# A change to a kernel

A Trainium2 kernel in raw Bass. Each change is traced through the code before it is run; then its result is given, and at the end why.

## The inputs

From the reference program:

~~~python
kernel_name = 'mk_macaron_d2_jaxref_r8_340bd6'
~~~

The reference program's inputs, by name, type and shape:

~~~text
L0_attn_x: float32 [2, 512, 256]
L0_attn_W_in: float32 [1024, 256]
L0_attn_conv_w: float32 [512, 4]
L0_attn_conv_b: float32 [512]
L0_attn_W_x: float32 [160, 512]
L0_attn_W_dt: float32 [512, 128]
L0_attn_b_dt: float32 [512]
L0_attn_A_log: float32 [512, 16]
L0_attn_Dp: float32 [512]
L0_attn_W_out: float32 [256, 512]
L0_ffn_W1: float32 [1024, 256]
L0_ffn_W2: float32 [256, 1024]
L0_ffn_W3: float32 [1024, 256]
L1_attn_Wq: float32 [256, 256]
L1_attn_bq: float32 [256]
L1_attn_Wk: float32 [256, 256]
L1_attn_bk: float32 [256]
L1_attn_Wv: float32 [256, 256]
L1_attn_bv: float32 [256]
L1_attn_Wo: float32 [256, 256]
L1_attn_bo: float32 [256]
L1_ffn_gate_w: float32 [8, 256]
L1_ffn_w1: float32 [8, 256, 176]
L1_ffn_w2: float32 [8, 176, 256]
L1_ffn_w3: float32 [8, 256, 176]
L1_ffn_sw1: float32 [256, 176]
L1_ffn_sw2: float32 [176, 256]
L1_ffn_sw3: float32 [256, 176]
~~~

## The kernel

This version passes the check below. Parts that the changes do not touch are left out, as marked.

~~~python
import concourse.bass as bass
from concourse import mybir
from contextlib import ExitStack
import numpy as np
F32 = mybir.dt.float32
BF16 = mybir.dt.bfloat16
ALU = mybir.AluOpType
ACT = mybir.ActivationFunctionType
AX = mybir.AxisListType
P = 128
NB, T, D = 2, 512, 256
TC, DC = T // P, D // P
FH = 1024
FM = FH // P
DI, DS, DTR, DCONV = 512, 16, 128, 4
EC = DI // P
NE, EH = 8, 176
RC = NE * EH // P
MH = (NE + 1) * EH
MM = -(-MH // P)
LAST_ROWS = MH - (MM - 1) * P
MOE_ORDER = list(range(RC, MM)) + list(range(RC))
NH, HD = 16, 16
SLOTS = 6
Q_RUNS = ((0, 3), (1, 2), (2, 1))
POS_ROW = SLOTS * HD
MAX_ROW = POS_ROW + 12
STACK = MAX_ROW + 3
# ... lines 29 to 34 stand in the diff
HH = NH // HALVES
COMB_AT = 768
VEC_ROWS = 3 * (DI // P) + 3 * DC
MOE_LOADS, COL_LOADS = 9, 2
FFN0, MAMBA, FFN1, MOE0, ATTN, MOE1 = range(6)
CF = {"ident": (0, 128), "hadamard": (128, 256), "lower": (256, 320)}
CF_COLS = 320
CB = {"ident": (0, 128), "mask_q": (128, 256), "mask_k": (256, 384), "pick": (384, 416),
      "expert": (416, 416 + RC * P), "zero": (416 + RC * P, 416 + RC * P + 512)}
CB_COLS = 416 + RC * P + 512
def build(nc, x, W_in, conv_w, conv_b, W_x, W_dt, b_dt, A_log, Dp, W_out, W1, W2, W3, Wq, bq, Wk, bk,
          Wv, bv, Wo, bo, gate_w, w1, w2, w3, sw1, sw2, sw3, const_f, const_b, aux_q, aux_k, out):
    ctx = ExitStack()
    with ctx:
        def sb(name, cols, dt=F32):
            return ctx.enter_context(nc.sbuf_tensor(name, [P, cols], dt))
        def sem(name):
            return ctx.enter_context(nc.semaphore(name))
        x_tok = sb("x_tok", NB * TC * D)
        xn_tok = sb("xn_tok", TC * D)
        xnT = sb("xnT", NB * DC * T)
        w1s, w3s = sb("w1s", DC * MH), sb("w3s", DC * MH)
        w2s = sb("w2s", MM * D)
        attn_w = sb("attn_w", 4 * DC * D)
        cf, cb = sb("cf", CF_COLS), sb("cb", CB_COLS, BF16)
        cols = sb("cols", 128)
        stats = sb("stats", 64)
        gated = sb("gated", 2 * T)
        route = sb("route", 1024)
        gateT = sb("gateT", DC * NE)
        sigT = sb("sigT", T)
# ... lines 66 to 71 left out
        PS = ctx.enter_context(nc.psum_tensor("PS", [P, 8 * 512], F32))
# ... lines 73 to 75 left out
        def bank(i, n=1):
            return PS[:, i * 512:(i + n) * 512]
# ... lines 78 to 87 left out
        c_convb, c_bdt, c_D = cols[:, 16:20], cols[:, 20:24], cols[:, 24:28]
        c_bq, c_bk, c_bv = cols[:, 28:30], cols[:, 30:32], cols[:, 32:34]
        minus_one = cols[:, 48:49]
        c_A = cols[:, 64:128]
        hid = R1
        xc, a = cut(R1, 0, EC * T)
        zs, a = cut(R1, a, EC * T)
        delta, a = cut(R1, a, EC * T)
        dtT, a = cut(R1, a, T)
        w2_raw, a = cut(R1, 0, DC * FH)
        w2_mix, a = cut(R1, a, DC * FH)
        w2_raw2, a = cut(R1, a, DC * FH)
        W1T, a = cut(R2, 0, DC * FH)
        W3T, a = cut(R2, a, DC * FH)
        W2T, a = cut(R2, a, FM * D)
        WinT, a = cut(R2, a, DC * 2 * DI)
        WxdT, a = cut(R2, a, EC * DTR)
        WxbT, a = cut(R2, a, EC * 96)
        WdtT, a = cut(R2, a, DI)
        WoutT, a = cut(R2, a, EC * D)
        q_stack, a = cut(R2, 0, NH * T, BF16)
        k_stack, a = cut(R2, a, NH * T, BF16)
        v_tok, a = cut(R2, a, TC * D)
        oT, a = cut(R2, a, DC * T)
        WqT, WkT, WvT, WoT = (attn_w[:, i * DC * D:(i + 1) * DC * D] for i in range(4))
        def part_of(parts, c, i):
            return parts[:, (c * 3 + i) * T:(c * 3 + i + 1) * T]
        raw = {}
        a = 0
        for name, n in (("W1", 2048), ("W3", 2048), ("Win", 2048), ("Wx", 512), ("Wxb", 512), ("Wdt", 512),
                        ("Wout", 1024), ("Wq", 512), ("Wk", 512), ("Wv", 512), ("Wo", 512), ("gate", 256), ("vec", 128)):
            raw[name], a = cut(R3, a, n)
        dx, a = cut(R3, 0, EC * T)
        dbx, a = cut(R3, a, 4 * 2 * T)
        hst, a = cut(R3, a, 2 * 2 * T)
        hc, a = cut(R3, a, 4 * 2 * T)
        sp_pos, sp_low = hc[:, 0:EC * T], hc[:, EC * T:2 * EC * T]
        c_bc, a = cut(R3, a, 2 * T)
        bc_stack, a = cut(R3, a, T, BF16)
        bc_rest, bc_hi, bc_mid = hst[:, 0:T], hst[:, T:3 * T // 2].bitcast(BF16), hst[:, 3 * T // 2:2 * T].bitcast(BF16)
        decay = (gated[:, :], route[:, :])
        q32, a = cut(R3, 0, DC * T)
        k32, a = cut(R3, a, DC * T)
        v32, a = cut(R3, a, DC * T)
        q_parts, a = cut(R3, a, 3 * DC * T, BF16)
        k_parts, a = cut(R3, a, 3 * DC * T, BF16)
        v_four, a = cut(R3, a, TC * 4 * 32)
        pT, a = cut(R3, a, 2 * PT_COLS)
        o_four, a = cut(R3, a, T)
        o_tok, a = cut(R3, a, TC * D)
        m_all, a = cut(R3, a, NH * TC)
        m_rest, a = cut(R3, a, NH * TC)
        m_parts, a = cut(R3, a, 3 * NH * TC, BF16)
        m_rows, a = cut(R3, a, HALVES * P, BF16)
        recip, a = cut(R3, a, 16)
        ld = {n: sem("ld_" + n) for n in ("x", "const", "W1", "W3", "W2", "Win", "Wx", "Wdt", "Wout", "attn",
                                          "cols", "gate", "vec", "moe", "bo", "aux")}
        prep_tr, prep_ev = sem("prep_tr"), [sem("prep_ev0"), sem("prep_ev1")]
        w2_mixed, w2_up, w2_ev, had_up, had_ev = (sem(n) for n in ("w2_mixed", "w2_up", "w2_ev", "had_up", "had_ev"))
        col_ready, a_ready = sem("col_ready"), sem("a_ready")
        var_ready, sd_ready = sem("var_ready"), sem("sd_ready")
        xn_done, xnT_tr, xnT_ev = sem("xn_done"), sem("xnT_tr"), sem("xnT_ev")
        down_done, resid_done = sem("down_done"), sem("resid_done")
        dve_chain = sem("dve_chain")
        stored = sem("stored")
        def stage_sems(stage, names):
            return {n: sem(f"s{stage}_{n}") for n in names}
        S = {}
        for st in (FFN0, FFN1):
            S[st] = stage_sems(st, ("up", "silu", "hid"))
        for st in (MOE0, MOE1):
# ... lines 159 to 165 stand in the diff
        def tap_at(b, c, tap):
            return b * len(TAPS) + (TAPS.index((c, tap)) + 1)
        S[ATTN] = stage_sems(ATTN, ("qkv", "cast", "rest", "v_ev", "vt", "vtok", "wroteq0", "wroteq1", "wrotek0",
                                    "wrotek1", "stacked0", "stacked1", "s1", "max", "mparts", "mt", "mrows", "mwrote0",
                                    "mwrote1", "mstacked0", "mstacked1", "s2", "p", "v4", "av", "o4", "ot", "otok",
                                    "oT_up", "oT", "rc"))
        CAST = {n: i + 1 for i, n in enumerate(("k32", "k_hi", "q_hi", "k_mid", "q_mid", "k_lo", "q_lo"))}
        REST = {n: i + 1 for i, n in enumerate(("q32", "k_1", "q_1", "k_2", "q_2"))}
        def cast_at(b, c, name):
            return b * (DC * len(CAST)) + (c * len(CAST) + CAST[name])
        def rest_at(b, c, name):
            return b * (DC * len(REST)) + (c * len(REST) + REST[name])
        HEADED = {"DVE": [resid_done, S[MAMBA]["mul"], S[MAMBA]["scan"], S[ATTN]["max"], S[ATTN]["otok"]]
                  + [S[st]["hid"] for st in (FFN0, FFN1, MOE0, MOE1)],
                  "ACT": [S[MAMBA]["cev"], S[ATTN]["p"], S[ATTN]["o4"]], "POOL": [S[MAMBA]["hc"]],
                  "PE": [S[MAMBA]["ys"], S[ATTN]["av"], S[ATTN]["ot"]]}
        def start_heads(eng, name):
            for h in HEADED[name]:
                eng.sem_inc(h, HEAD)
        def over_batches(eng, body, peeled=False):
            if peeled:
                body(0)
                body(1)
            else:
                with eng.Fori(0, NB) as b:
                    body(b)
        def add_softplus(eng, c, link, wait_for_log):
            pos, low, dt_, x_, o = (t[:, c * T:(c + 1) * T] for t in (sp_pos, sp_low, delta, xc, dx))
            link(eng.tensor_tensor(low, low, dt_, ALU.subtract))
            link(eng.tensor_tensor(low, pos, low, ALU.subtract))
            wait_for_log()
            link(eng.tensor_tensor(dt_, low, o, ALU.add))
            return eng.tensor_tensor(o, dt_, x_, ALU.mult)
        class TensorProgram:
            def __init__(self, pe):
                self.pe = pe
            def prepare(self):
                pe, n = self.pe, 0
                pe.wait_ge(ld["const"], 32)
                for name, groups in PREP:
                    pe.wait_ge(ld[PREP_LOAD[name]], PREP_COUNT[name])
                    for group in groups:
                        if n >= 2:
                            pe.wait_ge(prep_ev[n % 2], n // 2)
                        for at, width, src in group:
                            last = nc.tensor.transpose(bank(n % 2)[0:src.shape[1], at:at + width], src,
                                                       ident[0:width, 0:width])
                        last.then_inc(prep_tr, 1)
                        n += 1
                self.norm_transposes(1)
                for g in range(FM // 2):
                    pe.wait_ge(w2_mixed, 6)
                    if g >= 2:
                        pe.wait_ge(w2_ev, g - 1)
                    for j in range(2):
                        for k in range(DC):
                            src = w2_mix[:, k * FH + (2 * g + j) * P:k * FH + (2 * g + j + 1) * P]
                            last = nc.tensor.transpose(bank(2 + g % 2)[:, (2 * j + k) * P:(2 * j + k + 1) * P], src,
                                                       ident[:, :])
                    last.then_inc(w2_up, 1)
                for g in range(FM // 2):
# ... lines 227 to 231 left out
            def norm_transpose(self, k, ch):
# ... lines 233 to 235 left out
                for tc in range(TC):
                    last = nc.tensor.transpose(bank(7)[:, tc * P:(tc + 1) * P],
                                               xn_tok[:, tc * D + ch * P:tc * D + (ch + 1) * P], ident[:, :])
# ... lines 239 to 244 left out
            def down(self, it, chunks, bias=False):
                pe = self.pe
                pe.wait_ge(resid_done, HEAD + it)
                for tc in range(TC):
                    o = bank(5 + tc // 2)[:, (tc % 2) * D:(tc % 2 + 1) * D]
                    for i, (rows, lhs, rhs) in enumerate(chunks):
                        last = nc.tensor.matmul(o, lhs[0:rows, tc * P:(tc + 1) * P], rhs[0:rows, :],
                                                start=(i == 0), stop=(i == len(chunks) - 1 and not bias))
                    if bias:
# ... lines 254 to 270 left out
            def moe(self, st, b):
# ... lines 272 to 279 left out
                for p, m in enumerate(MOE_ORDER):
# ... lines 281 to 312 left out
            def mamba(self, b):
                pe, s, it = self.pe, S[MAMBA], 2 * MAMBA + b
                def project(o, w, stride, at, width):
                    for k in range(EC):
                        last = nc.tensor.matmul(o[0:width, :], w[:, k * stride + at:k * stride + at + width],
                                                xc[:, k * T:(k + 1) * T], start=(k == 0), stop=(k == EC - 1))
                    return last
                def steps(c):
                    nc.tensor.matmul(bank(2 + c), WdtT[:, c * P:(c + 1) * P], dtT, start=True, stop=True)\
                        .then_inc(s["dl"], 1)
                pe.wait_ge(xnT_ev, 2 * it + 2)
                for c in range(2 * EC):
                    if c == EC + 1:
                        pe.wait_ge(resid_done, HEAD + it)
                    for k in range(DC):
                        last = nc.tensor.matmul(bank(c), WinT[:, k * 2 * DI + c * P:k * 2 * DI + (c + 1) * P],
                                                self.input_rows(b, k), start=(k == 0), stop=(k == DC - 1))
                    last.then_inc(s["xp"] if c < EC else s["z"], 1)
                pe.wait_ge(s["xc"], b * EC + EC)
                project(bank(0), WxdT, DTR, 0, P).then_inc(s["dt"], 1)
                pe.wait_ge(s["dtT"], b + 1)
                steps(0)
                steps(1)
                pe.wait_ge(s["zs"], b * EC + EC)
                self.norm_transpose(it + 2, 0)
                project(bank(1), WxbT, 96, 0, 96).then_inc(s["bc"], 1)
                self.norm_transpose(it + 2, 1)
                steps(2)
                steps(3)
                def sums(half, j):
                    return bank(6 - 2 * half + j)
                def broadcast(half, n, u):
                    at = (b * 2 + half) * DS + n
                    pe.wait_ge(s["mul"], HEAD + at - 1)
                    nc.tensor.matmul(bank(u % 2), pick[0:96, bass.ds(n, 1)].broadcast_to([96, P]),
                                     bc_stack[0:96, :], start=True, stop=True).then_inc(s["B"], 1)
                    pe.wait_ge(s["cev"], HEAD + at - 1)
                    nc.tensor.matmul(bank(2 + u % 2), pick[0:96, bass.ds(n + DS, 1)].broadcast_to([96, P]),
                                     bc_stack[0:96, :], start=True, stop=True).then_inc(s["C"], 1)
                def add_state(half, n, slot, stop=False):
                    pe.wait_ge(s["hc"], HEAD + (b * 2 + half) * DS + n + 1)
                    for j in range(2):
                        last = nc.tensor.matmul(sums(half, j), ident[:, :],
                                                hc[:, slot * 2 * T + j * T:slot * 2 * T + (j + 1) * T],
# ... lines 357 to 365 stand in the diff
                        broadcast(half, u, u)
                        if half:
                            add_state(0, DS - 4 + u, u, stop=(u == 3))
                    with pe.Fori(1, DS // 4) as q:
                        for u in range(4):
                            broadcast(half, q * 4 + u, u)
                            add_state(half, q * 4 + u - 4, u)
                for u in range(4):
                    add_state(1, DS - 4 + u, u, stop=(u == 3))
                pe.wait_ge(s["yf"], b * 2 + 2)
                self.down(it, [(P, zs[:, c * T:(c + 1) * T], WoutT[:, c * D:(c + 1) * D]) for c in range(EC)])
            def attention(self, b):
                pe, s, it = self.pe, S[ATTN], 2 * ATTN + b
                pe.wait_ge(xnT_ev, 2 * it + 2)
                for n, (w, c) in enumerate(((WqT, 0), (WkT, 0), (WqT, 1), (WkT, 1), (WvT, 0), (WvT, 1))):
                    if n == 5:
                        pe.wait_ge(resid_done, HEAD + it)
                    for k in range(DC):
                        last = nc.tensor.matmul(bank(n), w[:, k * D + c * P:k * D + (c + 1) * P],
                                                self.input_rows(b, k), start=(k == 0), stop=(k == DC - 1))
                    last.then_inc(s["qkv"], 1)
                for c in range(DC):
                    self.norm_transpose(it + 2, c)
                    pe.wait_ge(s["v_ev"], b * DC + c + 1)
                    for tc in range(TC):
                        last = nc.tensor.transpose(bank(6 - 2 * c)[:, tc * P:(tc + 1) * P],
                                                   v32[:, c * T + tc * P:c * T + (tc + 1) * P], ident[:, :])
                    last.then_inc(s["vt"], 1)
                def scores_by_query(first, end, half, before):
                    with pe.Fori(first, end) as g:
                        for qc in range(TC):
# ... lines 397 to 483 left out
                self.down(it, [(P, oT[:, c * T:(c + 1) * T], WoT[:, c * D:(c + 1) * D]) for c in range(DC)], bias=True)
        class ScalarProgram:
            def __init__(self, act):
                self.act = act
            def prepare(self):
# ... lines 489 to 508 left out
                nc.scalar.mul(c_A, c_A, -1.0).then_inc(a_ready, 1)
# ... lines 510 to 537 left out
                    self.norm_sd(it + 2)
                nc.scalar.preload_act_table(ACT.Exp)
                act.wait_ge(s["score"], b + 1)
                nc.scalar.activation(sigT[0:NE, :], bank(7)[0:NE, :], ACT.Exp, scale=-1.0).then_inc(s["sig"], 1)
                nc.scalar.preload_act_table(ACT.Silu)
                for p in range(2):
                    self.gate(s, b, MM, p, p, True, LAST_ROWS if MOE_ORDER[p] == MM - 1 else P)
                act.wait_ge(s["combt"], b + 1)
                nc.scalar.activation(combT[0:3 * NE, :], bank(7)[0:3 * NE, :].bitcast(BF16)[:, 0:T], ACT.Copy)\
                    .then_inc(s["combT"], 1)
                with act.Fori(1, MM // 2) as q:
                    for p in range(2):
                        self.gate(s, b, MM, q * 2 + p, p, False)
                self.gate(s, b, MM, MM - 1, 0, False)
                if st == MOE0 or b == 0:
                    self.norm_evacuate(it + 2, 1 - b)
            def mamba(self, b):
                act, s, it = self.act, S[MAMBA], 2 * MAMBA + b
                act.wait_ge(col_ready, 1)
                nc.scalar.preload_act_table(ACT.Silu)
                def chunk(t, c):
                    return t[:, c * T:(c + 1) * T]
                for c in range(EC + 2):
                    if c < EC:
                        act.wait_ge(s["xp"], b * EC + c + 1)
                        nc.scalar.activation(chunk(xc, c), bank(c), ACT.Identity, bias=c_convb[:, c:c + 1],
                                             scale=c_convw[:, c * DCONV + 3:c * DCONV + 4]).then_inc(s["ini"], 1)
                    if c >= 2:
                        act.wait_ge(s["tap"], tap_at(b, c - 2, 0))
                        nc.scalar.activation(chunk(xc, c - 2), chunk(xc, c - 2), ACT.Silu).then_inc(s["xc"], 1)
                for c in range(EC):
# ... lines 569 to 591 stand in the diff
                act.wait_ge(a_ready, 2)
                def step(half, n, u):
                    at = (b * 2 + half) * DS + n
                    act.wait_ge(s["scan"], HEAD + at - 1)
                    for j in range(2):
                        c = 2 * half + j
                        last = nc.scalar.activation(decay[u % 2][:, j * T + 1:(j + 1) * T],
                                                    delta[:, c * T + 1:(c + 1) * T], ACT.Exp,
                                                    scale=c_A[:, bass.ds(n + c * DS, 1)])
                    last.then_inc(s["dA"], 1)
                    act.wait_ge(s["C"], at + 1)
                    act.wait_ge(s["hc"], HEAD + at - 1)
# ... lines 604 to 612 stand in the diff
            def attention(self, b):
                act, s, it = self.act, S[ATTN], 2 * ATTN + b
                def chunk(t, c):
                    return t[:, c * T:(c + 1) * T]
                def cast(c, name, dst, src, needs):
                    act.wait_ge(s["rest"], rest_at(b, c, needs))
                    nc.scalar.activation(dst, src, ACT.Copy).then_inc(s["cast"], 1)
                def keys(c):
                    act.wait_ge(s["qkv"], b * 6 + 2 * c + 2)
                    nc.scalar.activation(chunk(k32, c), bank(2 * c + 1), ACT.Identity, bias=c_bk[:, c:c + 1])\
                        .then_inc(s["cast"], 1)
                def split(c):
                    k, q = chunk(k32, c), chunk(q32, c)
                    act.wait_ge(s["cast"], cast_at(b, c, "k32"))
                    nc.scalar.activation(part_of(k_parts, c, 0), k, ACT.Copy).then_inc(s["cast"], 1)
                    cast(c, "q_hi", part_of(q_parts, c, 0), q, "q32")
                    cast(c, "k_mid", part_of(k_parts, c, 1), k, "k_1")
                    cast(c, "q_mid", part_of(q_parts, c, 1), q, "q_1")
                    cast(c, "k_lo", part_of(k_parts, c, 2), k, "k_2")
                    cast(c, "q_lo", part_of(q_parts, c, 2), q, "q_2")
                keys(0)
                split(0)
                keys(1)
                self.norm_sd(it + 2)
                for c in range(DC):
                    act.wait_ge(s["qkv"], b * 6 + 5 + c)
                    nc.scalar.activation(chunk(v32, c), bank(4 + c), ACT.Identity, bias=c_bv[:, c:c + 1])\
                        .then_inc(s["v_ev"], 1)
                for c in range(DC):
                    self.norm_evacuate(it + 2, 1 - b, (c,))
                    act.wait_ge(s["vt"], b * DC + c + 1)
# ... lines 644 to 672 left out
        class VectorProgram:
# ... lines 674 to 678 left out
            def link(self, ins):
                self.n += 1
                ins.then_inc(dve_chain, 1)
                self.dve.wait_ge(dve_chain, self.passes + (self.base + self.n))
            def stage(self, body, links, peeled=False):
                def one(b):
                    self.n, self.passes = 0, b * links
                    body(b)
                    assert self.n == links or (peeled and b and self.n < links), (self.n, links)
                over_batches(self.dve, one, peeled)
                self.base += NB * links
                self.n, self.passes = 0, 0
            def prepare(self):
# ... lines 692 to 702 left out
                for i, h in enumerate((1, 2, 4)):
                    def pair(t, side):
                        return t.rearrange("p (g s r) -> p g s r", s=2, r=h * P)[:, :, side, :]
                    for side, op in ((0, ALU.add), (1, ALU.subtract)):
# ... lines 707 to 712 left out
            def norm(self, b, k):
# ... lines 714 to 728 left out
                for tc in range(TC):
                    last = nc.vector.tensor_scalar(xn_tok[:, tc * D:(tc + 1) * D], rows[tc],
# ... lines 731 to 733 left out
            def residual(self, it, b, scale):
                dve = self.dve
                dve.wait_ge(down_done, it + 1)
                for h in range(2):
                    r = x_tok[:, bass.ds((b * TC + 2 * h) * D, 2 * D)]
                    last = nc.vector.scalar_tensor_tensor(r, bank(5 + h), scale, r, ALU.mult, ALU.add)
# ... lines 740 to 777 left out
            def route_weights(self, s, b):
# ... lines 779 to 795 left out
                eq = equal.rearrange("p (t f) -> p t f", t=TC)
                self.link(v.tensor_tensor(eq, eq, lower.unsqueeze(1).broadcast_to([P, TC, NE * NE]), ALU.mult))
                self.link(v.tensor_tensor(above, above, equal, ALU.add))
                self.link(v.reduce_sum(rank, above.rearrange("p (a f) -> p a f", f=NE), AX.X))
                self.link(v.scalar_tensor_tensor(weight, rank, 1.5, score, ALU.is_lt, ALU.mult))
                w3d = weight.rearrange("p (t e) -> p t e", t=TC)
                self.link(v.reduce_sum(total, w3d, AX.X))
                self.link(v.tensor_scalar_add(total, total, 1e-20))
                self.link(v.reciprocal(total, total))
                self.link(v.tensor_scalar(total, total, 2.5, None, ALU.mult))
                self.link(v.tensor_tensor(w3d, w3d, total.unsqueeze(2).broadcast_to([P, TC, NE]), ALU.mult))
                parts = route[:, COMB_AT:COMB_AT + n * 3 // 2].bitcast(BF16).rearrange("p (t i e) -> p t i e", t=TC, i=3)
                r3 = rest.rearrange("p (t e) -> p t e", t=TC)
                self.link(v.tensor_copy(parts[:, :, 0, :], w3d))
                self.link(v.tensor_tensor(r3, w3d, parts[:, :, 0, :], ALU.subtract))
                self.link(v.tensor_copy(parts[:, :, 1, :], r3))
                self.link(v.tensor_tensor(r3, r3, parts[:, :, 1, :], ALU.subtract))
                v.tensor_copy(parts[:, :, 2, :], r3).then_inc(s["comb"], 1)
            def mamba(self, b):
                dve, v, s, it = self.dve, nc.vector, S[MAMBA], 2 * MAMBA + b
                for t in decay:
                    last = v.memset(t.rearrange("p (c t) -> p c t", t=T)[:, :, 0:1], 0.0)
                last.then_inc(s["col0"], 1)
                for c, tap in TAPS:
                    lag = DCONV - 1 - tap
                    if tap == DCONV - 2:
                        dve.wait_ge(s["ini"], b * EC + c + 1)
                    else:
                        dve.wait_ge(s["tap"], tap_at(b, c, tap + 1))
                    o = xc[:, c * T + lag:(c + 1) * T]
                    v.scalar_tensor_tensor(o, bank(c)[:, 0:T - lag], c_convw[:, c * DCONV + tap:c * DCONV + tap + 1],
# ... lines 827 to 837 stand in the diff
                self.link(v.tensor_copy(bc_hi[0:96, :], ps))
                v.tensor_copy(bc_stack[0:32, :], bc_hi[0:32, :])
                self.link(v.tensor_tensor(bc_rest[0:96, :], ps, bc_hi[0:96, :], ALU.subtract))
                self.link(v.tensor_copy(bc_mid[0:96, :], bc_rest[0:96, :]))
# ... lines 842 to 849 stand in the diff
                    dve.wait_ge(s["scan"], HEAD + at - 3)
                    v.tensor_tensor(dbx[:, u * 2 * T:(u + 1) * 2 * T].rearrange("p (c t) -> p c t", c=2),
                                    dx[:, 2 * half * T:2 * (half + 1) * T].rearrange("p (c t) -> p c t", c=2),
                                    bank(u % 2).unsqueeze(1).broadcast_to([P, 2, T]), ALU.mult)\
                        .then_inc(s["mul"], 1)
                def scan(half, n, u):
                    at = (b * 2 + half) * DS + n
                    dve.wait_ge(s["dA"], at + 1)
                    dve.wait_ge(s["mul"], HEAD + at + 1)
                    dve.wait_ge(s["hc"], HEAD + at - 1)
                    v.tensor_tensor_scan(hst[:, (u % 2) * 2 * T:(u % 2 + 1) * 2 * T], decay[u % 2],
                                         dbx[:, u * 2 * T:(u + 1) * 2 * T], 0.0, ALU.mult, ALU.add)\
                        .then_inc(s["scan"], 1)
                def states(half, q, final=False):
                    for u in range(4):
# ... lines 865 to 871 stand in the diff
                    dve.wait_ge(s["ys"], HEAD + (b * 2 + half + 1) * DS)
                    for j in range(2):
                        c = 2 * half + j
                        ins = v.scalar_tensor_tensor(xc[:, c * T:(c + 1) * T], xc[:, c * T:(c + 1) * T],
                                                     c_D[:, c:c + 1], bank(6 - 2 * half + j), ALU.mult, ALU.add)
                    self.link(ins)
                    y = slice(2 * half * T, 2 * (half + 1) * T)
                    v.tensor_tensor(zs[:, y], xc[:, y], zs[:, y], ALU.mult).then_inc(s["yf"], 1)
                quads = DS // 4
# ... lines 881 to 886 stand in the diff
                with dve.Fori(1, quads - 1) as q:
                    states(1, q)
                states(1, quads - 1, final=True)
                finish(1)
                self.residual(it, b, 1.0)
            def attention(self, b):
                dve, v, s, it = self.dve, nc.vector, S[ATTN], 2 * ATTN + b
                v4 = v_four.rearrange("p (k j e) -> p k j e", k=TC, j=4)
                def rest(c, x, parts, part, needs):
                    dve.wait_ge(s["cast"], cast_at(b, c, needs))
                    x = x[:, c * T:(c + 1) * T]
                    v.tensor_tensor(x, x, part_of(parts, c, part), ALU.subtract).then_inc(s["rest"], 1)
                def queries(c):
                    dve.wait_ge(s["qkv"], b * 6 + 2 * c + 1)
                    v.tensor_scalar(q32[:, c * T:(c + 1) * T], bank(2 * c), c_bq[:, c:c + 1], HD ** -0.5,
                                    ALU.add, ALU.mult).then_inc(s["rest"], 1)
                queries(0)
                for c in range(DC):
                    rest(c, k32, k_parts, 0, "k_hi")
                    rest(c, q32, q_parts, 0, "q_hi")
                    rest(c, k32, k_parts, 1, "k_mid")
                    rest(c, q32, q_parts, 1, "q_mid")
                    if c == 0:
                        queries(1)
                        self.norm(1 - b, it + 2)
                self.link(v.memset(v_four, 0.0))
                v.memset(v4[:, :, :, HD:HD + 1], 1.0)
                def maxima(first, end):
                    with dve.Fori(first, end) as g:
                        for qc in range(TC):
# ... lines 917 to 954 left out
        def blocks(src, rows, width):
# ... lines 956 to 959 left out
            for g in range(0, len(flat), 4):
                out_.append([(i * P, P, f) for i, f in enumerate(flat[g:g + 4])])
# ... lines 962 to 969 left out
        PREP.append(("Wxb", [[(k * 32, 32, raw["Wxb"][0:32, k * P:(k + 1) * P]) for k in range(EC)]]))
        PREP_DST["Wxb"] = [(P, WxbT.rearrange("p (k i c) -> p k i c", k=EC, i=3), "three")]
# ... lines 972 to 979 left out
        def evacuate(eng, is_scalar, n, dst):
            _, d, kind = dst
            src = bank(n % 2)
            if kind == "three":
                src = src[:, 0:EC * 32].rearrange("p (k c) -> p k c", k=EC).unsqueeze(2).broadcast_to([P, EC, 3, 32])
# ... lines 985 to 989 left out
        def _(sp):
# ... lines 991 to 994 left out
            sp.dma_start(x_tok[:, :].rearrange("p (n d) -> p n d", d=D), x.rearrange("b (t p) d -> p (b t) d", p=P))\
                .then_inc(ld["x"], 16)
            sp.dma_start(cf[:, :], const_f).then_inc(ld["const"], 16)
            sp.dma_start(grid(raw["W1"], FM), rows_of(W1)).then_inc(ld["W1"], 16)
            sp.dma_start(grid(raw["W3"], FM), rows_of(W3)).then_inc(ld["W3"], 16)
            sp.dma_start(grid(w2_raw, DC), rows_of(W2)).then_inc(ld["W2"], 16)
            sp.dma_start(grid(raw["Win"], FM), rows_of(W_in)).then_inc(ld["Win"], 16)
            sp.dma_start(raw["Wx"], W_x[0:DTR, :]).then_inc(ld["Wx"], 16)
            sp.dma_start(raw["Wxb"][0:32, :], W_x[DTR:DTR + 2 * DS, :]).then_inc(ld["Wx"], 16)
            sp.dma_start(grid(raw["Wdt"], EC), rows_of(W_dt)).then_inc(ld["Wdt"], 16)
            sp.dma_start(grid(raw["Wout"], DC), rows_of(W_out)).then_inc(ld["Wout"], 16)
            for name, w in (("Wq", Wq), ("Wk", Wk), ("Wv", Wv), ("Wo", Wo)):
                sp.dma_start(grid(raw[name], DC), rows_of(w)).then_inc(ld["attn"], 16)
            for dst, w, sw in ((w1s, w1, sw1), (w3s, w3, sw3)):
                for k in range(DC):
                    v = dst[:, k * MH:(k + 1) * MH]
                    sp.dma_start(v[:, 0:NE * EH].rearrange("p (e h) -> p e h", e=NE),
                                 w[:, k * P:(k + 1) * P, :].rearrange("e p h -> p e h")).then_inc(ld["moe"], 16)
                sp.dma_start(dst[:, :].rearrange("p (k h) -> p k h", k=DC)[:, :, NE * EH:MH],
                             sw.rearrange("(k p) h -> p k h", p=P)).then_inc(ld["moe"], 16)
            sp.dma_start(w2s[:, 0:RC * D].rearrange("p (m d) -> p m d", m=RC),
                         w2.rearrange("e h d -> (e h) d").rearrange("(m p) d -> p m d", p=P)).then_inc(ld["moe"], 16)
            sp.dma_start(w2s[:, RC * D:(RC + 1) * D], sw2[0:P, :]).then_inc(ld["moe"], 16)
            sp.dma_start(w2s[0:LAST_ROWS, (RC + 1) * D:MM * D], sw2[P:EH, :]).then_inc(ld["moe"], 16)
            sp.wait_ge(down_done, 2 * FFN1 + 2)
            sp.dma_start(k_stack[POS_ROW:STACK, :], aux_k).then_inc(ld["aux"], 16)
            sp.dma_start(q_stack[POS_ROW:MAX_ROW, :], aux_q).then_inc(ld["aux"], 16)
            def attention_moves(b):
                s = S[ATTN]
                sources = (("k", k_parts, scratch_k, k_stack), ("q", q_parts, scratch_q, q_stack))
                for c in range(DC):
                    heads = slice(c * HH * T, (c + 1) * HH * T)
                    sp.wait_ge(s[f"stacked{c}"], b * 16 * 6)
                    for i, part in enumerate(("hi", "mid", "lo")):
                        for n, parts, scratch, _ in sources:
                            sp.wait_ge(s["cast"], cast_at(b, c, f"{n}_{part}"))
                            sp.dma_start(scratch[c, i].rearrange("d h t -> h d t"), part_of(parts, c, i))\
                                .then_inc(s[f"wrote{n}{c}"], 16)
                    for n, _, scratch, stack in sources:
                        sp.wait_ge(s[f"wrote{n}{c}"], (b + 1) * 16 * 3)
                        sp.wait_ge(s["s2"], b * NH)
                        sp.wait_ge(down_done, 2 * ATTN + b)
                        row = 0
                        for part, slots in Q_RUNS:
                            to = stack[row:row + slots * HD, heads]
                            if n == "k":
                                src = scratch[c, 0:slots].rearrange("i d h t -> (i d) (h t)")
                            else:
                                src = scratch[c, part:part + 1].rearrange("i d h t -> i d (h t)")\
                                    .broadcast_to([slots, HD, HH * T])
                            sp.dma_start(to, src).then_inc(s[f"stacked{c}"], 16)
                            row += slots * HD
                for half in range(HALVES):
                    sp.wait_ge(s["mrows"], b * HALVES + half + 1)
                    sp.dma_start(scratch_m[half], m_rows[0:3 * HH * TC, half * P:(half + 1) * P])\
                        .then_inc(s[f"mwrote{half}"], 16)
                    sp.wait_ge(s[f"mwrote{half}"], (b + 1) * 16)
                    sp.dma_start(q_stack[MAX_ROW:STACK, half * HH * T:(half + 1) * HH * T],
                                 scratch_m[half].rearrange("(i a) q -> i (a q)", i=3)).then_inc(s[f"mstacked{half}"], 16)
            over_batches(sp, attention_moves, peeled=True)
            for b in range(NB):
                sp.wait_ge(resid_done, HEAD + 2 * MOE1 + b + 1)
                sp.dma_start(out[b].rearrange("(t p) d -> p t d", p=P),
                             x_tok[:, b * TC * D:(b + 1) * TC * D].rearrange("p (t d) -> p t d", d=D))\
                    .then_inc(stored, 16)
            sp.wait_ge(stored, 32)
        @block.gpsimd
# ... lines 1062 to 1076 stand in the diff
                        pool.wait_ge(s["scan"], HEAD + at + 1)
                        pool.wait_ge(s["cev"], HEAD + at + 1)
                        pool.wait_ge(s["ys"], HEAD + at - 3)
                        nc.gpsimd.tensor_tensor(
                            hc[:, u * 2 * T:(u + 1) * 2 * T].rearrange("p (c t) -> p c t", c=2),
                            hst[:, (u % 2) * 2 * T:(u % 2 + 1) * 2 * T].rearrange("p (c t) -> p c t", c=2),
                            c_bc[:, (u % 2) * T:(u % 2 + 1) * T].unsqueeze(1).broadcast_to([P, 2, T]),
                            ALU.mult).then_inc(s["hc"], 1)
            start_heads(pool, "POOL")
            over_batches(pool, mamba)
        @block.scalar
        def _(act):
            act.dma_start(cb[:, :], const_b).then_inc(ld["const"], 16)
            act.dma_start(raw["gate"][0:NE, :], gate_w).then_inc(ld["gate"], 16)
            act.dma_start(bo_row[0:1, :], bo.rearrange("(a n) -> a n", a=1)).then_inc(ld["bo"], 16)
            at = 0
            for v in (conv_b, b_dt, Dp, bq, bk, bv):
                n = v.shape[0] // P
                act.dma_start(raw["vec"][at:at + n, :], v.rearrange("(c p) -> c p", p=P)).then_inc(ld["vec"], 16)
                at += n
            act.dma_start(c_convw.rearrange("p (c k) -> p c k", c=EC), conv_w.rearrange("(c p) k -> p c k", p=P))\
                .then_inc(ld["cols"], 16)
            act.dma_start(c_A.rearrange("p (c s) -> p c s", c=EC), A_log.rearrange("(c p) s -> p c s", p=P))\
                .then_inc(ld["cols"], 16)
            start_heads(act, "ACT")
            prog = ScalarProgram(act)
            prog.prepare()
            over_batches(act, lambda b: prog.ffn(FFN0, b))
            over_batches(act, prog.mamba)
            over_batches(act, lambda b: prog.ffn(FFN1, b))
            over_batches(act, lambda b: prog.moe(MOE0, b))
# ... lines 1108 to 1139 left out
def _constants():
# ... lines 1141 to 1168 left out
    pos = np.arange(T)
    halves = [(pos // P * P).astype(np.float32), (pos % P).astype(np.float32)]
    aux_q, aux_k = np.zeros((12, NH, T), np.float32), np.zeros((15, NH, T), np.float32)
    r = 0
    for sp in slope:
        for hv in halves:
            aux_q[r], aux_k[r] = sp[:, None], hv[None, :]
            aux_q[r + 6], aux_k[r + 6] = -hv[None, :], sp[:, None]
# ... lines 1177 to 1197 left out
~~~

## The check

Each version is built for the chip and then run in the instruction-level simulator with its race detector on. The run must end, and the outputs must be finite and agree with the reference within bounds. A version can fail by a data race, a semaphore race, a deadlock, NaN or inf, wrong values, a read of memory that it has not written, or a refusal by the build. The simulator fills memory that was never written with NaN and refuses most reads of bytes that still belong to an earlier tile.

## Change 1, to the kernel above

~~~diff
--- before.py
+++ after.py
@@ -29,6 +29,7 @@
 TILE_COLS = [T - P * kc for kc in range(TC)]
 TILE_AT = [0, 512, 1024, 512 + TILE_COLS[1]]
 PT_COLS = sum(TILE_COLS)
+SOFTPLUS_DVE, SOFTPLUS_POOL = (0, 3), (1, 2)
 EPS = 1e-5
 HEAD = 4
 HALVES = 2
@@ -159,7 +160,7 @@
             S[st] = stage_sems(st, ("up", "silu", "hid", "score", "sig", "sigt", "comb", "combt", "combT", "cb",
                                           "mixed"))
         S[MAMBA] = stage_sems(MAMBA, ("xp", "z", "ini", "tap", "xc", "zs", "dt", "dtT", "bc", "stack", "dl", "abs",
-                                      "e", "ln", "u", "sp1", "dx0", "dx1", "col0", "B", "C", "cev", "dA", "mul",
+                                      "e", "ln", "u", "sp", "dx", "dx_p", "col0", "B", "C", "cev", "dA", "mul",
                                       "scan", "hc", "ys", "yf"))
         TAPS = sorted(((c, DCONV - 2 - i) for c in range(EC) for i in range(DCONV - 1)),
                       key=lambda ct: (2 * ct[0] + (DCONV - 2 - ct[1]) * 1.5, ct[0]))
@@ -357,9 +358,9 @@
                                                 start=False, stop=stop)
                     last.then_inc(s["ys"], 1)
                 pe.wait_ge(s["stack"], b + 1)
-                pe.wait_ge(s["abs"], (b + 1) * EC)
                 pe.wait_ge(xnT_ev, 2 * it + 4)
                 for half in range(2):
+                    pe.wait_ge(s["abs"], b * EC + (half + 1) * 2)
                     for j in range(2):
                         nc.tensor.matmul(sums(half, j), ident_b[:, :], zero_b[:, :], start=True, stop=False)
                     for u in range(4):
@@ -569,23 +570,26 @@
                     act.wait_ge(s["z"], b * EC + c + 1)
                     nc.scalar.activation(chunk(zs, c), bank(EC + c), ACT.Silu).then_inc(s["zs"], 1)
                 self.norm_sd(it + 2)
+                nc.scalar.preload_act_table_set("natural_log_exp_and_others")
                 act.wait_ge(s["dt"], b + 1)
                 nc.scalar.activation(dtT, bank(0), ACT.Copy).then_inc(s["dtT"], 1)
-                nc.scalar.preload_act_table_set("natural_log_exp_and_others")
-                for c in range(EC):
+                def softplus_parts(c):
                     act.wait_ge(s["dl"], b * EC + c + 1)
-                    nc.scalar.activation(chunk(sp_pos, c), bank(2 + c), ACT.Relu, bias=c_bdt[:, c:c + 1])
+                    if c not in SOFTPLUS_DVE:
+                        nc.scalar.activation(chunk(sp_pos, c), bank(2 + c), ACT.Relu, bias=c_bdt[:, c:c + 1])
                     nc.scalar.activation(chunk(delta, c), bank(2 + c), ACT.Abs, bias=c_bdt[:, c:c + 1])\
                         .then_inc(s["abs"], 1)
                     act.wait_ge(s["abs"], b * EC + c + 1)
                     nc.scalar.activation(chunk(delta, c), chunk(delta, c), ACT.Exp, scale=-1.0).then_inc(s["e"], 1)
                     act.wait_ge(s["e"], b * EC + c + 1)
                     nc.scalar.activation(chunk(dx, c), chunk(delta, c), ACT.Ln, bias=1.0).then_inc(s["ln"], 1)
-                    if c >= DC:
+                    if c not in SOFTPLUS_DVE:
                         low = chunk(sp_low, c)
                         nc.scalar.activation(low, chunk(delta, c), ACT.Identity, bias=1.0).then_inc(s["u"], 1)
-                        act.wait_ge(s["u"], b * 4 + (2 * (c - DC) + 1))
+                        act.wait_ge(s["u"], b * 4 + (2 * SOFTPLUS_POOL.index(c) + 1))
                         nc.scalar.activation(low, low, ACT.Identity, bias=minus_one).then_inc(s["u"], 1)
+                for c in range(EC - 1):
+                    softplus_parts(c)
                     if c < DC:
                         self.norm_evacuate(it + 2, 1 - b, (c,))
                 act.wait_ge(s["col0"], b + 1)
@@ -604,9 +608,12 @@
                     nc.scalar.activation(c_bc[:, (u % 2) * T:(u % 2 + 1) * T], bank(2 + u % 2), ACT.Copy)\
                         .then_inc(s["cev"], 1)
                 for half in range(2):
-                    act.wait_ge(s[f"dx{half}"], (b + 1) * 2)
+                    act.wait_ge(s["dx"], b * 2 + half + 1)
+                    act.wait_ge(s["dx_p"], b * 2 + half + 1)
                     for u in range(4):
                         step(half, u, u)
+                    if half == 0:
+                        softplus_parts(EC - 1)
                     with act.Fori(1, DS // 4) as q:
                         for u in range(4):
                             step(half, q * 4 + u, u)
@@ -827,11 +834,14 @@
                                            o, ALU.mult, ALU.add).then_inc(s["tap"], 1)
                 self.norm(1 - b, it + 2)
                 def softplus(c):
+                    dve.wait_ge(s["dl"], b * EC + c + 1)
+                    v.tensor_scalar(sp_pos[:, c * T:(c + 1) * T], bank(2 + c), c_bdt[:, c:c + 1], 0.0,
+                                    ALU.add, ALU.max)
                     dve.wait_ge(s["e"], b * EC + c + 1)
                     low, e = sp_low[:, c * T:(c + 1) * T], delta[:, c * T:(c + 1) * T]
                     self.link(v.tensor_scalar(low, e, 1.0, 1.0, ALU.add, ALU.subtract))
                     add_softplus(v, c, lambda ins: self.link(ins), lambda: dve.wait_ge(s["ln"], b * EC + c + 1))\
-                        .then_inc(s["dx0"], 1)
+                        .then_inc(s["dx"], 1)
                 softplus(0)
                 dve.wait_ge(s["bc"], b + 1)
                 ps = bank(1)[0:96, :]
@@ -842,8 +852,8 @@
                 v.tensor_copy(bc_stack[32:64, :], bc_mid[32:64, :])
                 self.link(v.tensor_tensor(bc_rest[0:96, :], bc_rest[0:96, :], bc_mid[0:96, :], ALU.subtract))
                 v.tensor_copy(bc_stack[64:96, :], bc_rest[64:96, :]).then_inc(s["stack"], 1)
-                softplus(1)
-                dve.wait_ge(s["dx0"], (b + 1) * 2)
+                dve.wait_ge(s["dx"], b * 2 + 1)
+                dve.wait_ge(s["dx_p"], b * 2 + 1)
                 def times_b(half, n, u):
                     at = (b * 2 + half) * DS + n
                     dve.wait_ge(s["B"], at + 1)
@@ -865,7 +875,8 @@
                         if u < 3 or not final:
                             times_b(half, q * 4 + u + 1, (u + 1) % 4)
                         elif half == 0:
-                            dve.wait_ge(s["dx1"], (b + 1) * 2)
+                            dve.wait_ge(s["dx"], b * 2 + 2)
+                            dve.wait_ge(s["dx_p"], b * 2 + 2)
                             times_b(1, 0, 0)
                         scan(half, q * 4 + u, u)
                 def finish(half):
@@ -881,6 +892,7 @@
                 times_b(0, 0, 0)
                 with dve.Fori(0, quads - 1) as q:
                     states(0, q)
+                softplus(3)
                 states(0, quads - 1, final=True)
                 states(1, 0)
                 finish(0)
@@ -1062,15 +1074,15 @@
         def _(pool):
             def mamba(b):
                 s = S[MAMBA]
-                for c in (2, 3):
-                    links = [(b * 2 + c - 2) * 3]
+                for i, c in enumerate(SOFTPLUS_POOL):
+                    links = [(b * 2 + i) * 3]
                     def link(ins):
                         links[0] += 1
-                        ins.then_inc(s["sp1"], 1)
-                        pool.wait_ge(s["sp1"], links[0])
-                    pool.wait_ge(s["u"], b * 4 + (2 * (c - DC) + 2))
+                        ins.then_inc(s["sp"], 1)
+                        pool.wait_ge(s["sp"], links[0])
+                    pool.wait_ge(s["u"], b * 4 + (2 * i + 2))
                     add_softplus(nc.gpsimd, c, link, lambda: pool.wait_ge(s["ln"], b * EC + c + 1))\
-                        .then_inc(s["dx1"], 1)
+                        .then_inc(s["dx_p"], 1)
                 with pool.Fori(0, 2 * DS // 4) as q:
                     for u in range(4):
                         at = b * 2 * DS + q * 4 + u
~~~

### Trace

1. The hunks, in order.
 - Constants: `SOFTPLUS_DVE, SOFTPLUS_POOL = (0, 3), (1, 2)`.
 - Semaphores: `sp1`, `dx0`, `dx1` become `sp`, `dx`, `dx_p`.
 - PE: the wait for all four `abs` becomes a wait per half, `b*EC + (half+1)*2`, ahead of the zero matmuls into `sums(half, j)`.
 - ACT: the table preload moves up; `softplus_parts(c)` drops Relu and the `u` pair for chunks 0 and 3; chunks 0..2 run before the steps, chunk 3 after steps 0..3 of half 0.
 - ACT half loop: waits on `dx` and `dx_p`.
 - DVE `softplus(c)`: a new `tensor_scalar` reads `bank(2 + c)` and writes `sp_pos`; the increment is now `dx`.
 - DVE: `softplus(1)` goes; waits become `dx` and `dx_p`, also before `times_b(1, 0, 0)`.
 - DVE: `softplus(3)` is placed between `states(0, 0..2)` and `states(0, 3, final=True)`.
 - Pool: chunks become (1, 2), with `sp` and `dx_p`.

2. Semaphore counts. DVE gives `dx` two per batch, `b*2+1` after chunk 0 and `b*2+2` after chunk 3. Pool gives `dx_p` two per batch, chunk 1 then chunk 2. Half 0 needs `dx` chunks 0 and 1, so `dx >= b*2+1` and `dx_p >= b*2+1` match; half 1 needs chunks 2 and 3, and both waits at `b*2+2` match. `u` gets two increments for each of chunks 1 and 2: ACT waits `b*4+1` and `b*4+3`, Pool waits `b*4+2` and `b*4+4`. Pool links: three per chunk, at `(b*2+i)*3`. The number of DVE links per batch is unchanged, since two calls of `softplus` stay two calls. Each of these semaphores has one incrementing engine, so this suspicion closes.

3. Can the late chunk deadlock? ACT runs steps 0..3, then chunk 3, which waits only for `dl >= b*4+4`. PE issues `steps(3)` before its first broadcast, so that is met. ACT step 3 waits `scan >= 4+at-1`, with `at = 32b+3`; locally that is two scans, which DVE does in `states(0, 0)` with no need of chunk 3. DVE reaches `softplus(3)` after scan 11, which needs ACT's `dA` through n = 11, past chunk 3 on ACT. PE's half-1 wait `abs >= 4b+4` is met by ACT early in half 0. No cycle appears.

4. PSUM reuse by PE. `steps(c)` writes bank 2+c. The C broadcast of half 0 writes banks 2 and 3; `abs >= 4b+2` covers ACT's reads of those, and `stack >= b+1` comes after DVE's `softplus(0)` on bank 2. Half 1 zeroes banks 4 and 5; `abs >= 4b+4` covers ACT. For DVE's read of bank 5, PE's `broadcast(0, 15)` waits `mul >= 4+at-1`, that is 14 products locally. By the end of `states(0, 2)` DVE has issued n = 0..12, thirteen products; the fourteenth is issued after `softplus(3)` and its linked waits. So PE's write to bank 5 is ordered after that read.

5. Is the new DVE read of `bank(2 + c)` ordered against ACT's read of the same bank? For c = 0 DVE waits `dl >= 4b+1`, then reads bank 2. ACT waits `dl >= 4b+1` too, then runs Abs on bank 2. No semaphore goes between them before both have read. The Trainium skill's PSUM page states that ScalarE and VectorE reading one bank and quadrant at once raises `PSUM_COLLISION`, reads against reads included. This is a possible bank conflict. Bank 5 has the same unpaired waits, though DVE usually arrives there long after ACT. The strength depends on whether the checker counts read pairs, so it stands as a second finding.

6. Where do the softplus temporaries live? `sp_pos, sp_low = hc[:, 0:EC * T], hc[:, EC * T:2 * EC * T]`, with `hc` 8T columns wide, and the diff leaves this line alone. For c = 3, `sp_pos` is `hc[3T:4T]` and `sp_low` is `hc[7T:8T]`. Pool's loop writes slot u at `hc[u*2T:(u+1)*2T]`, so those are the second halves of slot 1 (2T..4T) and slot 3 (6T..8T). Chunks 0, 1 and 2 finish before the loop uses `hc`: Pool handles 1 and 2 earlier on its own queue. Chunk 0 ends before `dx`, which gates `times_b` and so the scans that Pool waits for. Chunk 3 now runs in the middle of the loop.

7. By hand at the insertion, b = 0, half 0. DVE has issued scans n = 0..11. Scan 11 waited `hc >= 4+10`, so Pool has completed n = 0..9; n = 10 and n = 11 may be pending. Pool's n = 11 waits `scan >= 4+12`, which the last scan before `softplus(3)` supplies, and then writes slot 3, `hc[6T:8T]`. DVE meanwhile runs `tensor_scalar(low, e, ...)` into `hc[7T:8T]`. Does DVE wait for `hc` of n = 11 first? Its waits in `softplus(3)` are `dl >= 4`, `e >= 4`, `dve_chain` and later `ln >= 4`; ACT met the first, second and fourth around its step 3. None concerns `hc` or `ys`. So Pool's write and DVE's writes of the same bytes are unordered.

8. The other direction. `sp_pos` overwrites `hc[3T:4T]`, slot 1, holding state n = 9 for chunk 1. PE reads it in `add_state(0, 9, 1)` from `hc[... slot*2T + T ...]` with j = 1. DVE never waits `ys`. What bounds PE's progress from DVE's side? Scan 11 needs product 11, which needs broadcast B of n = 11. `broadcast(0, 11)` is issued after `add_state(0, 6, 2)`, and `add_state(0, 9, 1)` is issued only after `broadcast(0, 13)`. `broadcast(0, 13)` waits `mul >= 4+12`, the product n = 11, and before it PE also runs the broadcast of n = 12 and `add_state(0, 8, 0)`. `times_b(0, 12)`, before scan 11, waits B of n = 12, so PE need only have reached n = 12's broadcast. Nothing forces the read of slot 1 to have completed before DVE overwrites it. If DVE comes first, the sums also take softplus values for state 9.

9. The remaining operands are ordinary: DVE's `tensor_scalar` reads one PSUM tensor and an SBUF pointer scalar, and its output is fp32 SBUF. `sp_pos` for chunk 0 is read only after the next, linked instruction on the in-order queue completes. The relocated table preload stands before an ACT Copy; the Trainium skill lists copy as filler in every set.

10. Ranking. The temporaries of chunk 3 share `hc` slots 1 and 3 with live states, and no wait relates DVE to Pool's write of n = 11 or PE's read of n = 9. That absence holds in each batch, so a detector that looks at ordering should report it. The unordered ACT and DVE reads of bank 2 point to the same class and come earlier in time. Wrong sums would follow, but a race report should come first. The forecast is a data race.

Verdict before the run: it fails with a data race (chance of passing: 3 in 100).

### Result

The version failed with a data race.

~~~text
PsumBankConflict: PSUM bank conflict (core 0): Activation READ(PS) and the earlier DVE READ(PS) both use PSUM bank 2, partitions 0-31, and nothing orders them: the earlier instruction is DVE instruction #118 and engine Activation is only synchronized with DVE instructions through #112.
Prior Instruction I-1721 : DVE TensorScalarPtr wait:S[s1_dl]>=R[DVE_tmp_1599] out=[dt.float32@R3_set+8192:[[13568, 128], [1, 512]]] in=[dt.float32@PS_set+1024:[[4096, 128], [1, 512]], dt.float32@cols_set+20:[[128, 128], [1, 1]], 0] op0=AluOpType.add reverse0=False op1=AluOpType.max reverse1=False apply_transpose=False is_tensor_scalar_addr=False is_scalar_tensor_tensor=False is_tensor_tensor_scan=False negate_second_output=False 
Current Instruction I-516 : ACT Activation wait:S[s1_dl]>=R[Activation_tmp_463] out=[dt.float32@R1_set+4096:[[6656, 128], [1, 512]]] in=[dt.float32@PS_set+1024:[[4096, 128], [1, 512]], dt.float32@cols_set+20:[[128, 128], [1, 1]], 1, 0] func=ActivationFunctionType.Abs  update:S[s1_abs]++1
~~~

## Trying a fix

Step 5: at PS_set+1024, bank 2, DVE I-1721 and ACT Abs I-516 both wait only on s1_dl. Ordering DVE behind s["abs"] cures chunks 0 and 3. Steps 6 to 8 also need DVE scratch outside live hc; only DVE uses dbx in the loop.

~~~diff
--- before.py
+++ after.py
@@ -193,4 +193,6 @@
         def add_softplus(eng, c, link, wait_for_log):
             pos, low, dt_, x_, o = (t[:, c * T:(c + 1) * T] for t in (sp_pos, sp_low, delta, xc, dx))
+            if c in SOFTPLUS_DVE:
+                pos, low = dbx[:, 2 * T:3 * T], dbx[:, 3 * T:4 * T]
             link(eng.tensor_tensor(low, low, dt_, ALU.subtract))
             link(eng.tensor_tensor(low, pos, low, ALU.subtract))
@@ -835,9 +837,9 @@
                 self.norm(1 - b, it + 2)
                 def softplus(c):
-                    dve.wait_ge(s["dl"], b * EC + c + 1)
-                    v.tensor_scalar(sp_pos[:, c * T:(c + 1) * T], bank(2 + c), c_bdt[:, c:c + 1], 0.0,
+                    dve.wait_ge(s["abs"], b * EC + c + 1)
+                    v.tensor_scalar(dbx[:, 2 * T:3 * T], bank(2 + c), c_bdt[:, c:c + 1], 0.0,
                                     ALU.add, ALU.max)
                     dve.wait_ge(s["e"], b * EC + c + 1)
-                    low, e = sp_low[:, c * T:(c + 1) * T], delta[:, c * T:(c + 1) * T]
+                    low, e = dbx[:, 3 * T:4 * T], delta[:, c * T:(c + 1) * T]
                     self.link(v.tensor_scalar(low, e, 1.0, 1.0, ALU.add, ALU.subtract))
                     add_softplus(v, c, lambda ins: self.link(ins), lambda: dve.wait_ge(s["ln"], b * EC + c + 1))\
~~~

The `abs` wait orders both bank reads, and ACT reaches each `abs` without needing that DVE read. Slot 1 of `dbx` is free at `softplus(3)`: scan 11 waits for `hc` of n = 9, which follows scan 9. The linked uses end before `times_b` writes n = 13 there. Live `hc` states are untouched, and link counts stay equal. The risk is an ordering in the left-out lines, so a pass is likely. Chance of passing: 87 in 100.

The patched version passed the check.

The run confirms that the patched version passes, not that the `dbx` move was needed, since no run tested it alone; the version was not run on a chip. The `abs` wait cures the race, and DVE keeps its share of the softplus. "cures chunks 0 and 3" overclaims: chunk 3 needed no cure, because scan 11's `dA` wait already puts DVE behind that `Abs`. Chunk 0's move to `dbx` exceeds the need.

## Why change 1 failed

In the passing kernel `Relu` and `Abs` both ran on ACT, a single engine, and DVE's softplus did not touch the bank. The deciding rule is in the message: ScalarE and VectorE both use one PSUM bank and quadrant, reads included, and nothing orders them; by the Trainium skill's PSUM page, ScalarE and VectorE on one bank and quadrant at once collide, reads included, and colliding reads mostly return wrong data. A chip could return wrong data where the two overlap (not run).

The trace in hindsight. The forecast was right, but the trace ranked step 5's pair second, behind the `hc` overlap of steps 6 to 8.

Step 1, inexact: chunk 0 had no `u` pair to drop, since the old test was `if c >= DC`, that is chunks 2 and 3. Chunk 1 gains one.

Step 3, inexact: "which waits only for `dl >= b*4+4`". Chunk 3 on ACT also waits for `abs` and `e`; ACT raises both itself before each wait, so the conclusion stands.

Step 5, false: "Bank 5 has the same unpaired waits, though DVE usually arrives there long after ACT". DVE always comes after: scan 11 waits `dA` for n = 11, which ACT issues after `Abs` of chunk 3, as step 3 itself counted.

Step 7, false: "ACT met the first, second and fourth". The first, `dl`, is raised by PE in `steps(c)`; ACT raises only `e` and `ln`. The finding does not rest on it, since none of these waits concerns `hc`.

Step 8, false: "DVE never waits `ys`". `finish(half)` waits for it, at 4+16 for b = 0, half 0, though only after `softplus(3)`.

The result settles step 5's doubt: read pairs count. The `hc` overlap recounts correctly, but no run shows it; the patched version lacks it, since the temporaries of chunks 0 and 3 move to slot 1 of `dbx`.

To carry over. When an access to a PSUM bank moves from one engine to another, look for an order, direct or through a chain of other waits, between it and the other engines' accesses to the same bank and quadrant, reads included; a shared wait on the producer does not order them.
